# A change to a kernel

A Trainium2 kernel in raw Bass. Each change is traced through the code before it is run; then its result is given, and at the end why.

## The inputs

The reference program's inputs, by name, type and shape:

~~~text
x: float32 [1, 256, 512]
ctx_2048: float32 [1, 4096, 512]
L0_xattn_wq: float32 [512, 512]
L0_xattn_bq: float32 [512]
L0_xattn_wkv: float32 [1024, 512]
L0_xattn_bkv: float32 [1024]
L0_xattn_wp: float32 [512, 512]
L0_xattn_bp: float32 [512]
L0_attn_weight_qkv: float32 [3072, 512]
L0_attn_weight_proj: float32 [512, 2048]
L0_ffn_w_gate_up: float32 [4096, 512]
L0_ffn_w_down: float32 [512, 2048]
~~~

## The kernel

This version passes the check below. Parts that the changes do not touch are left out, as marked.

~~~python
from contextlib import ExitStack
import numpy as np
import concourse.bass as bass
from concourse import mybir
F32 = mybir.dt.float32
F32R = mybir.dt.float32r
BF16 = mybir.dt.bfloat16
ALU = mybir.AluOpType
ACT = mybir.ActivationFunctionType
AX = mybir.AxisListType
P = 128
N = 256
NT = N // P
# ... lines 14 to 27 left out
XSCALE = float(DH) ** -0.5
NKV = 4
QPG = 4
# ... lines 31 to 36 stand in the diff
EPS = 1e-5
CTX0 = 2
NCTX = M // D
# ... lines 40 to 42 left out
FF0 = SQ0 + 2 * NKV
FF_UNITS = 4
NSTREAM = FF0 + 3 * FF_UNITS
class Order:
    def __init__(self, eng, sem):
        self.eng, self.sem, self.base, self.n, self.start = eng, sem, 0, 0, 0
    def step(self, instruction):
        instruction.then_inc(self.sem, 1)
        self.n += 1
        self.eng.wait_ge(self.sem, self.base + self.n)
    def enter(self, done_before, i, steps):
        self.base, self.n, self.steps = done_before + i * steps, 0, steps
    def leave(self, done_before, iterations):
        assert self.n == self.steps, (self.n, self.steps)
        self.base, self.n = done_before + iterations * self.steps, 0
def positive(value):
    return not isinstance(value, int) or value > 0
def wait(eng, sem, value):
    if positive(value):
        eng.wait_ge(sem, value)
def perceiver(nc, x_in, stream, wq_in, wp_in, bias_cols, bias_rows, out):
    with ExitStack() as ctx:
        def sem(name):
            return ctx.enter_context(nc.semaphore(name))
        def sb(name, shape, dt, scope=None):
            return (scope or ctx).enter_context(nc.sbuf_tensor(name, shape, dt))
# ... lines 69 to 82 left out
        ident = sb("ident", [P, P], F32)
# ... lines 84 to 93 left out
        tok_inv = sb("tok_inv", [P, NT], F32)
        m_part = sb("m_part", [P, CHUNKS, NT], F32)
        neg_m = sb("neg_m", [P, NT], F32)
# ... lines 97 to 103 stand in the diff
        with ExitStack() as ab:
            v_all = sb("v_all", [P, H, MT, DH], F32, ab)
            with ExitStack() as prep:
# ... lines 107 to 137 left out
        with ExitStack() as cd:
            f_ring.append(sb("f_ring2", [P, KT, D], F32, cd))
            h_ring.append(sb("h_ring2", [P, KT, D], F32R, cd))
            l_ring.append(sb("l_ring2", [P, KT, D], F32R, cd))
            xt_h = sb("xt_h", [P, KT, N], F32R, cd)
            xt_l = sb("xt_l", [P, KT, N], F32R, cd)
# ... lines 144 to 150 stand in the diff
                vs_l = sb("vs_l", [P, NT, NKV * HD], F32R, c)
                vg_h = sb("vg_h", [P, NT, HD], F32R, c)
# ... lines 153 to 161 stand in the diff
                gate = sb("gate", [P, 2, D], F32, d)
                hid = sb("hid", [P, 2, D], F32, d)
                ht_h = sb("ht_h", [P, KT, N], F32R, d)
                ht_l = sb("ht_l", [P, KT, N], F32R, d)
        ps = ctx.enter_context(nc.psum_tensor("ps", [P, 8, 512], F32))
        def bank(i):
            return ps[:, i, :]
# ... lines 169 to 177 left out
        piece_h, piece_l, wv_loaded = sem("piece_h"), sem("piece_l"), sem("wv_loaded")
        x_loaded, rows_loaded, w_loaded = sem("x_loaded"), sem("rows_loaded"), [sem("w_loaded0"), sem("w_loaded1")]
        biases_loaded = sem("biases_loaded")
# ... lines 181 to 187 stand in the diff
        q_done, qh_ready, ql_ready = sem("q_done"), sem("qh_ready"), sem("ql_ready")
        q_stored = sem("q_stored")
        v_done, v_evac = sem("v_done"), sem("v_evac")
# ... lines 191 to 202 left out
        ot_evac, merge_done, o_done = sem("ot_evac"), sem("merge_done"), sem("o_done")
        proj_done = sem("proj_done")
# ... lines 205 to 211 stand in the diff
        pp_done = sem("pp_done")
        gu_done, gate_ready, hid_ready = sem("gu_done"), sem("gate_ready"), sem("hid_ready")
# ... lines 214 to 222 left out
        def high(act, s, which, loads):
            act.wait_ge(f_loaded[which], 16 * loads)
            nc.scalar.copy(h_ring[which][:], f_ring[which][:]).then_inc(h_ready, 1)
        def low(dve, s, which):
# ... lines 227 to 232 stand in the diff
        def wait_piece(eng, kt, piece, chunk, n):
            if kt < KT - 1:
# ... lines 235 to 237 left out
        def three_pass(out_ap, lh, ll, rh, rl, start, stop):
            nc.tensor.matmul(out_ap, lh, rh, start=start, stop=False)
            nc.tensor.matmul(out_ap, lh, rl, start=False, stop=False)
            return nc.tensor.matmul(out_ap, ll, rh, start=False, stop=stop)
        def row_statistics(order, t):
            order.step(nc.vector.bn_stats(stats[:, t, :], x_cur[:, t, :]))
            order.step(nc.vector.bn_aggr(mean_var[:, t, :], stats[:, t, :]))
            nc.vector.tensor_scalar_add(var_eps[:, t:t + 1], mean_var[:, t, 1:2], EPS).then_inc(var_ready, 1)
        def normalize_rows(dve, nth):
            for t in range(NT):
                dve.wait_ge(rstd_ready, NT * nth + t + 1)
                nc.vector.tensor_scalar(x_hat[:, t, :], x_cur[:, t, :], mean_var[:, t, 0:1], rstd[:, t:t + 1],
                                        ALU.subtract, ALU.mult).then_inc(xhat_ready, 1)
        def quantize(order, values, biggest, scale, inverse, tiles):
            order.step(nc.vector.tensor_reduce(biggest, values, axis=AX.X, op=ALU.max,
                                               apply_absolute_value=True))
            scales(order, biggest, scale, inverse)
            for t in range(tiles):
                order.step(nc.vector.tensor_scalar(values[:, t, :], values[:, t, :], inverse[:, t:t + 1],
                                                   MAGIC, ALU.mult, ALU.add))
            order.step(nc.vector.tensor_scalar(values, values, MAGIC, QMAX, ALU.subtract, ALU.min))
        def scales(order, biggest, scale, inverse):
            order.step(nc.vector.tensor_scalar(scale, biggest, 1.0 / QMAX, QMIN_SCALE, ALU.mult, ALU.max))
            order.step(nc.vector.reciprocal(inverse, scale))
        def quantize_tokens(order, values, tok_q, heads_maxima=None):
            order.step(nc.vector.tensor_reduce(amax[:], values[:] if heads_maxima is None else heads_maxima[:],
                                               axis=AX.X, op=ALU.max, apply_absolute_value=True))
            scales(order, amax[:], tok_s[:], tok_inv[:])
            for t in range(NT):
                order.step(nc.vector.tensor_scalar(values[:, t, :], values[:, t, :], tok_inv[:, t:t + 1],
                                                   MAGIC, ALU.mult, ALU.add))
                order.step(nc.vector.tensor_scalar(values[:, t, :], values[:, t, :], MAGIC, QMAX,
                                                   ALU.subtract, ALU.min))
                nc.vector.tensor_scalar_max(tok_q[:, t, :], values[:, t, :], -QMAX).then_inc(quant_ready, 1)
        def transpose_tokens(t, tok_q):
            to = bank(4 + t).bitcast(BF16).rearrange("p (k n) -> p k n", n=P)
            for kt in range(KT):
                last = nc.tensor.transpose(to[:, kt, :], tok_q[:, t, kt * P:(kt + 1) * P], ident_b[:])
            return last
        def is_last(g):
            return isinstance(g, int) and g == NKV - 1
        def is_last_unit(u):
            return isinstance(u, int) and u == FF_UNITS - 1
        def needs_third(u):
            return not isinstance(u, int) or u + 2 < FF_UNITS
        @block.sync
        def _(sp):
# ... lines 285 to 301 left out
            def load_q(to, done, h):
                for r, src in enumerate((qh_dram, qh_dram, ql_dram)):
                    sp.dma_start(to[r * DH:(r + 1) * DH, :].bitcast(F32), src[bass.ts(h, DH), :]).then_inc(done, 16)
# ... lines 305 to 385 left out
            with sp.Fori(1, FF_UNITS) as u:
                for k, which in enumerate((2, 0, 1)):
# ... lines 388 to 394 left out
        def _(pool):
            order = Order(pool, pool_order)
# ... lines 397 to 401 left out
            order.step(nc.gpsimd.memset(minus_half[:], -0.5))
            for tile in (ident, ident_b, pick):
                order.step(nc.gpsimd.memset(tile[:], 0.0))
            nc.gpsimd.memset(ones[:], 1.0).then_inc(consts_ready, 1)
            for tile in (ident, ident_b):
                nc.gpsimd.affine_select(out=tile[:], in_=tile[:], compare_op=ALU.not_equal, fill=1.0, base=0,
                                        pattern=[[-1, P]], channel_multiplier=1).then_inc(consts_ready, 1)
            for first in range(0, P, DH):
                order.step(nc.gpsimd.affine_select(out=pick[:, 0:DH], in_=pick[:, 0:DH], compare_op=ALU.not_equal,
                                                   fill=1.0, base=-first, pattern=[[-1, DH]], channel_multiplier=1))
                order.step(nc.gpsimd.affine_select(out=pick[:, DH:DH + 1], in_=pick[:, DH:DH + 1],
                                                   compare_op=ALU.not_equal, fill=1.0, base=-first,
                                                   pattern=[[-1, 1]], channel_multiplier=1))
# ... lines 415 to 422 left out
            def sum_chunks(h, p):
                for n, c in enumerate(SUM_CHUNKS[1:]):
                    pool.wait_ge(exp_done, 8 * h + c + 1)
                    if n == 0:
                        wait(pool, sums_used, h - 1)
                    else:
                        pool.wait_ge(sums_done, NSUMS * h + n)
                    nc.gpsimd.tensor_tensor(p_sum[:, p, :], p_ring[:, 0, :] if n == 0 else p_sum[:, p, :],
                                            p_ring[:, c % 4, :], ALU.add).then_inc(sums_done, 1)
# ... lines 432 to 436 left out
                sum_chunks(2 * i, 0)
                sum_chunks(2 * i + 1, 1)
# ... lines 439 to 445 stand in the diff
                wait(pool, av_done, 4 * g)
                nc.gpsimd.tensor_copy(vg_h[:], vs_h[:, :, bass.ts(g, HD)].bitcast(F32)).then_inc(vg_ready, 1)
                nc.gpsimd.tensor_copy(vg_l[:], vs_l[:, :, bass.ts(g, HD)].bitcast(F32)).then_inc(vg_ready, 1)
            def low_part(s, w):
                pool.wait_ge(h_ready, s + 1)
                nc.gpsimd.tensor_tensor(l_ring[w][:], f_ring[w][:], h_ring[w][:].bitcast(F32),
                                        ALU.subtract).then_inc(l_ready, 1)
            copy_group(0)
            with pool.Fori(0, NKV - 1) as g:
# ... lines 455 to 460 left out
        def _(act):
            for kt in range(KT):
                act.wait_ge(piece_loaded[kt], 32)
                for raw, h, _ in first_pieces(kt):
                    nc.scalar.copy(h, raw).then_inc(piece_h if kt < KT - 1 else h_ready, 1)
# ... lines 466 to 474 left out
            def evacuate_tokens(transposed_before, tok_t):
                for t in range(NT):
                    act.wait_ge(tr_done, transposed_before + t + 1)
                    nc.scalar.copy(tok_t[:, :, t * P:(t + 1) * P], bank(4 + t).bitcast(BF16).rearrange(
                        "p (k n) -> p k n", n=P)[:, 0:KT, :]).then_inc(tr_evac, 1)
            def evacuate_transposed(count, banks, to):
                act.wait_ge(tr_done, count)
                for i, b in enumerate(banks):
                    per = KT // len(banks)
                    nc.scalar.copy(to[:, per * i:per * (i + 1), :].rearrange("p k n -> p (k n)"),
                                   bank(b).bitcast(BF16)).then_inc(tr_evac, 1)
            def context_chunk(i, k):
                c = 2 * i + k
                first, second = (isinstance(i, int) and c == n for n in range(2))
                if not first:
                    act.wait_ge(v_done, 4 * c)
                    high(act, c + 3, 1 - k, i + 1)
                for g in range(KT):
                    act.wait_ge(k_done, 4 * c + g + 1)
                    wait(act, k_stored[g], 32 * c)
                    nc.scalar.activation(kh_buf[:, g, :], bank(g % 2), ACT.Identity,
                                         bias=biases[:, KT + g:KT + g + 1]).then_inc(kh_evac, 1)
                    if first and g == 1:
                        act.wait_ge(wv_loaded, 16)
                        nc.scalar.copy(wkv_h[1][:], wkv_raw[:, 1]).then_inc(h_ready, 1)
                if first:
# ... lines 501 to 504 left out
                for mt in range(4):
# ... lines 506 to 508 left out
                    nc.scalar.copy(v_all[:, :, 4 * c + mt, :],
                                   bank(2 + mt % 2).rearrange("p (h d) -> p h d", d=DH)).then_inc(v_evac, 1)
                if second:
                    act.wait_ge(row_done, 1)
                    nc.scalar.copy(swp_row[:], bank(5)).then_inc(row_evac, 1)
                    act.wait_ge(row_done, 2)
                    nc.scalar.copy(sx_row[:], bank(6)[:, 0:N]).then_inc(row_evac, 1)
# ... lines 516 to 520 left out
            def evacuate_output(h):
                act.wait_ge(sums_used, h + 1)
                nc.scalar.copy(o_t[:], bank(6)).then_inc(ot_evac, 1)
            def exponentials(h, first=False):
                for c in range(CHUNKS):
                    if c == 1 and not first:
                        evacuate_output(h - 1)
                    act.wait_ge(s_done, 8 * h + c + 1)
                    wait(act, pv_done, 8 * h + c - 3)
                    summed = SUMS_BEFORE[c]
                    if summed is not None:
                        wait(act, sums_done, NSUMS * h + summed)
                    nc.scalar.activation(p_ring[:, c % 4, :], ps[:, 2 * (c % 2):2 * (c % 2) + 2, :].rearrange(
                        "p b n -> p (b n)"), ACT.Exp, scale=XSCALE).then_inc(exp_done, 1)
            exponentials(0, first=True)
# ... lines 536 to 541 left out
            def normalized_high(nth):
                for u in range(2):
                    act.wait_ge(xt_done, 2 * nth + u + 1)
                    nc.scalar.copy(xt_h[:, 2 * u:2 * u + 2, :].rearrange("p k n -> p (k n)"),
                                   bank(6 + u)).then_inc(xth_ready, 1)
            def flat(ap):
                return ap.rearrange("p a n -> p (a n)")
            normalized_high(0)
            for u in range(2):
                act.wait_ge(lin_done, 1 + u)
                nc.scalar.copy(flat(kt_h[:, 2 * u:2 * u + 2, :]), bank(4 + u)).then_inc(linh_ready, 1)
            high(act, SQ0, 0, uses(SQ0))
            for t in range(NT):
# ... lines 555 to 575 stand in the diff
                def half_high(w, half):
                    if half == 0:
                        act.wait_ge(f_loaded[w], 16 * (g + SQ0 // 2 + w))
                    at = slice(half * KT // 2, (half + 1) * KT // 2)
                    ins = nc.scalar.copy(h_ring[w][:, at, :], f_ring[w][:, at, :])
                    if half == 1:
                        ins.then_inc(h_ready, 1)
# ... lines 583 to 589 stand in the diff
                exponential(2, g)
# ... lines 591 to 606 stand in the diff
                    half_high(1, 0)
                else:
                    high(act, FF0, 2, uses(FF0))
                transposed_high(3)
                output_high(2)
# ... lines 612 to 624 stand in the diff
            group(NKV - 1)
            act.wait_ge(pp_done, NT * NKV)
            high(act, FF0 + 2, 1, uses(FF0 + 2))
            normalized_high(1)
            def silu(u, v):
                act.wait_ge(gu_done, 4 * u + 2 * v + 1)
                wait(act, hid_ready, 2 * u + v - 1)
                nc.scalar.activation(gate[:, v, :], bank(v), ACT.Silu).then_inc(gate_ready, 1)
            def hidden_high(u, v):
                act.wait_ge(hid_ready, 2 * u + v + 1)
                if v == 0:
                    wait(act, down_done, NT * u)
                nc.scalar.copy(flat(ht_h[:, 2 * v:2 * v + 2, :]), hid[:, v, :]).then_inc(hth_ready, 1)
# ... lines 638 to 659 left out
        def _(dve):
            order = Order(dve, dve_order)
            for kt in range(KT):
                for n, (raw, h, l) in enumerate(first_pieces(kt)):
                    wait_piece(dve, kt, piece_h, h_ready, n + 1)
                    nc.vector.tensor_tensor(l, raw, h.bitcast(F32), ALU.subtract).then_inc(
# ... lines 666 to 674 left out
            def weight_and_token_rows():
                dve.wait_ge(consts_ready, 3)
                for o in range(KT):
                    nc.vector.tensor_scalar(diag[:, o, :], ident[:], wp_s[:, o:o + 1], None,
                                            ALU.mult).then_inc(diag_ready, 1)
                dve.wait_ge(row_done, 1)
                for t in range(NT):
                    nc.vector.tensor_scalar(diag[:, t, :], ident[:], tok_s[:, t:t + 1], None,
                                            ALU.mult).then_inc(diag_ready, 1)
            def split_queries():
                dve.wait_ge(row_evac, 2)
                for g in range(KT):
                    dve.wait_ge(q_done, g // 2 + 1)
                    at = slice((g % 2) * N, (g % 2 + 1) * N)
                    order.step(nc.vector.scalar_tensor_tensor(
                        out=q_f, in0=bank(7 if g < 2 else 4)[:, at], scalar=wq_s[:, g:g + 1], in1=sx_row[:],
                        op0=ALU.mult, op1=ALU.mult))
                    nc.vector.tensor_scalar(qh_buf[:, g, :].bitcast(F32R), q_f, biases[:, g:g + 1], None,
                                            ALU.add).then_inc(qh_ready, 1)
                    dve.wait_ge(qh_ready, g + 1)
                    nc.vector.scalar_tensor_tensor(out=ql_buf[:, g, :].bitcast(F32R), in0=q_f, scalar=biases[:, g:g + 1],
                                                   in1=qh_buf[:, g, :], op0=ALU.add,
                                                   op1=ALU.subtract).then_inc(ql_ready, 1)
                    dve.wait_ge(ql_ready, g + 1)
            def k_low(c, g):
                dve.wait_ge(kh_evac, 4 * c + g + 1)
                nc.vector.scalar_tensor_tensor(out=kl_buf[:, g, :], in0=bank(g % 2),
                                               scalar=biases[:, KT + g:KT + g + 1],
                                               in1=kh_buf[:, g, :].bitcast(F32), op0=ALU.add,
                                               op1=ALU.subtract).then_inc(kl_evac, 1)
# ... lines 705 to 707 left out
            nc.vector.tensor_tensor(wkv_l[1][:], wkv_raw[:, 1], wkv_h[1][:].bitcast(F32),
                                    ALU.subtract).then_inc(l_ready, 1)
# ... lines 710 to 732 left out
            def chunk_maxima(h, first, last, mc0=0):
                for j in range(first, last):
                    dve.wait_ge(max_done, 16 * h + 2 * mc0 + j + 1)
                    nc.vector.reduce_max(m_part[:, mc0 + j // NT, j % NT:j % NT + 1], bank(4 + j % 2),
                                         AX.X).then_inc(max_read, 1)
# ... lines 738 to 750 left out
            def negate_maximum(h):
# ... lines 752 to 754 left out
                order.step(nc.vector.tensor_reduce(neg_hl[:, :, 0].bitcast(F32R),
                                                   m_part[:].rearrange("p c t -> p t c"), axis=AX.X, op=ALU.max,
                                                   negate=True))
                for t in range(NT):
                    nc.vector.tensor_scalar(neg_hl[:, t, 1:2], neg_m[:, t:t + 1], neg_hl[:, t, 0:1], None,
                                            ALU.subtract).then_inc(negm_ready, 1)
# ... lines 761 to 764 left out
            def normalize_output(h):
                dve.wait_ge(merge_done, h + 1)
                order.step(nc.vector.reciprocal(r_den[:], bank(7).rearrange("p (t c) -> p t c", c=64)[:, 0:NT, DH]))
                for t in range(NT):
                    nc.vector.scalar_tensor_tensor(out=o_all[:, t, bass.ts(h, DH)], in0=bank(7)[:, 64 * t:64 * t + DH],
                                                   scalar=r_den[:, t:t + 1], in1=bv_row[:, bass.ts(h, DH)],
                                                   op0=ALU.mult, op1=ALU.add).then_inc(o_done, 1)
            def output_maximum(h):
                dve.wait_ge(o_done, NT * h + NT)
                order.step(nc.vector.tensor_reduce(a_part[:, :, h], o_all[:, :, bass.ts(h, DH)], axis=AX.X,
# ... lines 775 to 779 left out
            def head(h, p, next_ones=4):
                first = isinstance(h, int) and h == 0
                if next_ones is not None:
                    chunk_maxima(h + 1, 4, 12)
                if not first:
# ... lines 785 to 788 left out
                if not first:
# ... lines 790 to 794 left out
            with dve.Fori(0, H // 2 - 2) as i:
                order.enter(4, i, 8)
                head(2 * i + 1, 1)
                head(2 * i + 2, 0)
                order.leave(4, H // 2 - 2)
# ... lines 800 to 806 left out
            for t in range(NT):
                dve.wait_ge(proj_done, t + 1)
                order.step(nc.vector.scalar_tensor_tensor(out=x_hat[:, t, :], in0=bank(t), scalar=tok_s[:, t:t + 1],
                                                          in1=swp_row[:], op0=ALU.mult, op1=ALU.mult))
                order.step(nc.vector.tensor_tensor(x_cur[:, t, :], x_cur[:, t, :], x_hat[:, t, :], ALU.add))
                row_statistics(order, t)
            normalize_rows(dve, 1)
            def flat(ap):
                return ap.rearrange("p a n -> p (a n)")
            def low_of(to, whole, high_part, done):
                nc.vector.tensor_tensor(to, whole, high_part.bitcast(F32), ALU.subtract).then_inc(done, 1)
            def normalized_low(nth):
                for u in range(2):
                    dve.wait_ge(xth_ready, 2 * nth + u + 1)
                    low_of(flat(xt_l[:, 2 * u:2 * u + 2, :]), bank(6 + u), flat(xt_h[:, 2 * u:2 * u + 2, :]),
                           xtl_ready)
            normalized_low(0)
            for u in range(2):
                dve.wait_ge(linh_ready, 1 + u)
                low_of(flat(kt_l[:, 2 * u:2 * u + 2, :]), bank(4 + u), flat(kt_h[:, 2 * u:2 * u + 2, :]), linl_ready)
            low(dve, SQ0, 0)
            for t in range(NT):
# ... lines 829 to 903 stand in the diff
                row_statistics(order, t)
            normalize_rows(dve, 2)
# ... lines 906 to 909 left out
            def hidden(u, v):
                dve.wait_ge(gate_ready, 2 * u + v + 1)
                dve.wait_ge(gu_done, 4 * u + 2 * v + 2)
                nc.vector.tensor_tensor(hid[:, v, :], gate[:, v, :], bank(2 + v), ALU.mult).then_inc(hid_ready, 1)
            def hidden_low(u, v):
                dve.wait_ge(hth_ready, 2 * u + v + 1)
                low_of(flat(ht_l[:, 2 * v:2 * v + 2, :]), hid[:, v, :], flat(ht_h[:, 2 * v:2 * v + 2, :]),
# ... lines 917 to 935 left out
            for t in range(NT):
                dve.wait_ge(down_done, NT * (FF_UNITS - 1) + t + 1)
                nc.vector.tensor_tensor(x_cur[:, t, :], x_cur[:, t, :], bank(4 + t), ALU.add).then_inc(down_added, 1)
        @block.tensor
        def _(pe):
            def at128(t):
                return slice(t * P, (t + 1) * P)
# ... lines 943 to 945 left out
            def transpose_weights(which, banks):
                for kt in range(KT):
                    to = bank(banks[kt // 2]).bitcast(BF16)
                    for ot in range(KT):
                        last = nc.tensor.transpose(to[:, (kt % 2) * D + ot * P:(kt % 2) * D + (ot + 1) * P],
                                                   w_q[which][:, ot, at128(kt)], ident_b[:])
# ... lines 952 to 964 left out
            def project_queries():
# ... lines 966 to 972 left out
                for g in range(KT):
                    to = bank(7 if g < 2 else 4)[:, (g % 2) * N:(g % 2 + 1) * N]
                    for kt in range(KT):
                        last = nc.tensor.matmul(to, wq_t[:, kt, at128(g)], in_t[:, kt, :], start=kt == 0,
# ... lines 977 to 979 left out
            def maximum_tile(j, to, k_at, p, before):
                wait(pe, max_read, before - 1)
# ... lines 982 to 990 left out
            def context_chunk(i, k):
                c = 2 * i + k
                first, second, last_one = (isinstance(i, int) and c == n for n in (0, 1, NCTX - 1))
                if not first:
                    split_chunk(c + CTX0)
                for g in range(KT):
                    wait(pe, kl_evac, 4 * c + g - 1)
# ... lines 998 to 1008 left out
                for mt in range(4):
                    if second and mt == 3:
                        transpose_wp()
                    wait(pe, v_evac, 4 * c + mt - 1)
# ... lines 1013 to 1040 left out
            def maximum_rows(h):
                pe.wait_ge(negm_ready, NT * h + NT)
                wait(pe, o_done, NT * h - NT)
# ... lines 1044 to 1055 left out
            def scores(h, p, loads, c):
# ... lines 1057 to 1061 left out
                wait(pe, exp_done, 8 * h + c - 1)
# ... lines 1063 to 1067 left out
            def values(h, p, loads, c):
                pe.wait_ge(exp_done, 8 * h + c + 1)
                if c == 0:
                    pe.wait_ge(vh_loaded[p], 16 * loads)
                    wait(pe, ot_evac, h)
# ... lines 1073 to 1081 left out
            def denominators(probabilities):
                for k in range(4):
                    last = nc.tensor.matmul(bank(6)[k * DH:(k + 1) * DH, N:2 * N], ones_col[:],
                                            probabilities[:, k * N:(k + 1) * N], start=False, stop=False,
                                            skip_group_check=True)
                return last
            def head(h, p, loads, next_loads, after_loads, first=False):
                for i in range(4):
# ... lines 1090 to 1102 left out
                    if i == 1 and not first:
# ... lines 1104 to 1109 left out
                    elif not first:
# ... lines 1111 to 1115 left out
            head(0, 0, 1, 1, 2, first=True)
# ... lines 1117 to 1129 left out
            for t in range(NT):
                pe.wait_ge(tr_evac, 7 + t)
                for kt in range(KT):
                    last = nc.tensor.matmul(bank(t), out_t[:, kt, at128(t)], wp_t[:, kt, :], start=kt == 0,
                                            stop=kt == KT - 1)
                last.then_inc(proj_done, 1)
            def transpose_normalized(nth):
                for t in range(NT):
                    pe.wait_ge(xhat_ready, NT * nth + t + 1)
                    for kt in range(KT):
                        last = nc.tensor.transpose(
                            bank(6 + kt // 2)[:, (kt % 2) * N + t * P:(kt % 2) * N + (t + 1) * P],
                            x_hat[:, t, at128(kt)], ident[:])
                        if t == NT - 1 and kt % 2 == 1:
                            last.then_inc(xt_done, 1)
            def project_to_columns(w, u, to, after_norm=None):
                for v in range(2):
                    for kt in range(KT):
                        if after_norm is not None and v == 0 and kt % 2 == 0:
                            pe.wait_ge(xtl_ready, 2 * after_norm + kt // 2 + 1)
                        last = three_pass(to[:, v * N:(v + 1) * N], h_ring[w][:, kt, at128(2 * u + v)],
                                          l_ring[w][:, kt, at128(2 * u + v)], xt_h[:, kt, :], xt_l[:, kt, :],
# ... lines 1152 to 1158 left out
            for t in range(NT):
                pe.wait_ge(linl_ready, t + 1)
                for kt in range(KT):
                    last = three_pass(bank(4 + t), xt_h[:, kt, at128(t)], xt_l[:, kt, at128(t)],
                                      h_ring[1][:, kt, :], l_ring[1][:, kt, :], kt == 0, kt == KT - 1)
                last.then_inc(lin_done, 1)
            split_chunk(SQ0)
            for u in range(2):
                pe.wait_ge(linl_ready, 3 + u)
# ... lines 1168 to 1177 stand in the diff
                def next_query(u):
                    pe.wait_ge(linl_ready, 2 * g + 5 + u)
                    if u == 0:
                        split_chunk(2 * g + SQ0 + 1)
                    project_to_columns(1, u, bank(4 + u)).then_inc(lin_done, 1)
# ... lines 1183 to 1201 stand in the diff
                                      l_ring[w][:, j, :], first and j == 0, stop)
                def project_head(j):
# ... lines 1204 to 1208 left out
                if first:
# ... lines 1210 to 1212 left out
                if not first:
# ... lines 1214 to 1216 left out
                    if more:
# ... lines 1218 to 1221 left out
                if more:
# ... lines 1223 to 1225 left out
                if more:
# ... lines 1227 to 1231 left out
                if more:
# ... lines 1233 to 1236 left out
                if more:
# ... lines 1238 to 1252 left out
            with nc.tensor.Fori(1, NKV - 1) as g:
                group(g)
            group(NKV - 1)
            transpose_normalized(2)
            def gate_and_up(u, v, s, w, after_norm=None):
                split_chunk(s)
                wait(pe, hid_ready, 2 * u + v - 1)
                for q in range(2):
                    project_to_columns(w, q, bank(2 * q + v), after_norm if q == 0 else None).then_inc(gu_done, 1)
            def unit(u):
# ... lines 1263 to 1267 left out
                for half in range(2):
                    pe.wait_ge(htl_ready, 2 * u + half + 1)
                    for t in range(NT):
                        for kt in (2 * half, 2 * half + 1):
                            last = three_pass(bank(4 + t), ht_h[:, kt, at128(t)], ht_l[:, kt, at128(t)],
                                              h_ring[w][:, kt, :], l_ring[w][:, kt, :],
                                              isinstance(u, int) and u == 0 and kt == 0,
# ... lines 1275 to 1330 left out
~~~

## The check

Each version is built for the chip and then run in the instruction-level simulator with its race detector on. The run must end, and the outputs must be finite and agree with the reference within bounds. A version can fail by a data race, a semaphore race, a deadlock, NaN or inf, wrong values, a read of memory that it has not written, or a refusal by the build. The simulator fills memory that was never written with NaN and refuses most reads of bytes that still belong to an earlier tile.

## Change 1, to the kernel above

~~~diff
--- before.py
+++ after.py
@@ -31,6 +31,7 @@
 HD = 128
 SSCALE = float(HD) ** -0.5
 MASKED = -3.0e38
+BLOCKS = NT * (NT + 1) // 2
 MAGIC = 12582912.0
 QMAX = 127.0
 QMIN_SCALE = 1e-8
@@ -97,7 +98,6 @@
         neg_hl = sb("neg_hl", [P, NT, 2], F32)
         r_den = sb("r_den", [P, NT], F32)
         a_part = sb("a_part", [P, NT, H], F32)
-        s_max = sb("s_max", [P, 2, NT], F32)
         s_bias = sb("s_bias", [P, 2, NT], F32)
         s_sum = sb("s_sum", [P, 2, NT], F32)
         s_inv = sb("s_inv", [P, 2, NT], F32)
@@ -144,7 +144,9 @@
             out_q = sb("out_q", [P, NT, D], BF16, cd)
             out_t = sb("out_t", [P, KT, N], BF16, cd)
             with ExitStack() as c:
-                mask = sb("mask", [P, NT, N], F32, c)
+                mask = sb("mask", [P, P], F32, c)
+                mask_r = sb("mask_r", [P, P], F32R, c)
+                ident_r = sb("ident_r", [P, P], F32R, c)
                 kt_h = sb("kt_h", [P, NKV, N], F32R, c)
                 kt_l = sb("kt_l", [P, NKV, N], F32R, c)
                 vs_h = sb("vs_h", [P, NT, NKV * HD], F32R, c)
@@ -153,9 +155,9 @@
                 vg_l = sb("vg_l", [P, NT, HD], F32R, c)
                 qt_h = sb("qt_h", [P, QPG, N], F32R, c)
                 qt_l = sb("qt_l", [P, QPG, N], F32R, c)
-                probs = sb("probs", [P, 2, NT, N], F32, c)
-                pt_h = sb("pt_h", [P, 2, NT, N], F32R, c)
-                pt_l = sb("pt_l", [P, 2, NT, N], F32R, c)
+                probs = sb("probs", [P, 2, BLOCKS * P], F32, c)
+                pt_h = sb("pt_h", [P, 2, BLOCKS * P], F32R, c)
+                pt_l = sb("pt_l", [P, 2, BLOCKS * P], F32R, c)
                 ot_h = sb("ot_h", [P, QPG, N], F32R, c)
                 ot_l = sb("ot_l", [P, QPG, N], F32R, c)
             with ExitStack() as d:
@@ -181,7 +183,7 @@
         w_used = sem("w_used")
         consts_ready = sem("consts_ready")
         pool_order, dve_order = sem("pool_order"), sem("dve_order")
-        dve_order_b, dve_order_c, dve_order_d = sem("dve_order_b"), sem("dve_order_c"), sem("dve_order_d")
+        dve_order_b, dve_order_c = sem("dve_order_b"), sem("dve_order_c")
         var_ready, rstd_ready = sem("var_ready"), sem("rstd_ready")
         quant_ready, tr_done, tr_evac = sem("quant_ready"), sem("tr_done"), sem("tr_evac")
         diag_ready, row_done, row_evac = sem("diag_ready"), sem("row_done"), sem("row_evac")
@@ -205,7 +207,8 @@
         xhat_ready, xt_done, xth_ready, xtl_ready = sem("xhat_ready"), sem("xt_done"), sem("xth_ready"), sem("xtl_ready")
         mask_ready = sem("mask_ready")
         lin_done, linh_ready, linl_ready = sem("lin_done"), sem("linh_ready"), sem("linl_ready")
-        sc_done, sc_read, bias_ready = sem("sc_done"), sem("sc_read"), sem("bias_ready")
+        sc_done, bias_ready, inv_ready = sem("sc_done"), sem("bias_ready"), sem("inv_ready")
+        mask_rounded = sem("mask_rounded")
         pe_ready, pn_ready = sem("pe_ready"), sem("pn_ready")
         pt_done, pth_ready, ptl_ready = sem("pt_done"), sem("pth_ready"), sem("ptl_ready")
         vg_ready, av_done, oth_ready, otl_ready = sem("vg_ready"), sem("av_done"), sem("oth_ready"), sem("otl_ready")
@@ -227,6 +230,8 @@
             dve.wait_ge(h_ready, s + 1)
             nc.vector.tensor_tensor(l_ring[which][:], f_ring[which][:], h_ring[which][:].bitcast(F32),
                                     ALU.subtract).then_inc(l_ready, 1)
+        def seen_keys(st):
+            return slice(st * P, st * P + (st + 1) * P)
         def first_pieces(kt):
             return ((wkv_raw[:, 0, kt, :], wkv_h[0][:, kt, :], wkv_l[0][:, kt, :]),
                     (f_ring[0][:, kt, :], h_ring[0][:, kt, :], l_ring[0][:, kt, :]))
@@ -439,7 +444,7 @@
             pool.wait_ge(o_done, NT * H)
             order.step(nc.gpsimd.memset(mask[:], 0.0))
             nc.gpsimd.affine_select(out=mask[:], in_=mask[:], compare_op=ALU.is_ge, fill=MASKED, base=0,
-                                    pattern=[[P, NT], [-1, N]], channel_multiplier=1).then_inc(mask_ready, 1)
+                                    pattern=[[-1, P]], channel_multiplier=1).then_inc(mask_ready, 1)
             inverse_roots(1)
             pool.wait_ge(linl_ready, 4)
             def copy_group(g):
@@ -555,21 +560,30 @@
                 act.wait_ge(lin_done, 3 + t)
                 nc.scalar.copy(vs_h[:, t, :], bank(4 + t)).then_inc(linh_ready, 1)
             high(act, SQ0 + 1, 1, uses(SQ0 + 1))
+            def scaled_query(u):
+                nc.scalar.activation(flat(qt_h[:, 2 * u:2 * u + 2, :]), bank(4 + u), ACT.Copy,
+                                     scale=SSCALE).then_inc(linh_ready, 1)
             for u in range(2):
                 act.wait_ge(lin_done, 5 + u)
-                nc.scalar.copy(flat(qt_h[:, 2 * u:2 * u + 2, :]), bank(4 + u)).then_inc(linh_ready, 1)
+                scaled_query(u)
             def exponential(j, g):
-                act.wait_ge(bias_ready, 4 * g + j + 1)
+                wait(act, pt_done, 4 * g + j - 1)
                 for st in range(NT):
-                    nc.scalar.activation(probs[:, j % 2, st, :], probs[:, j % 2, st, :], ACT.Exp,
-                                         bias=s_bias[:, j % 2, st:st + 1], scale=SSCALE,
+                    act.wait_ge(bias_ready, 8 * g + 2 * j + st + 1)
+                    nc.scalar.activation(probs[:, j % 2, seen_keys(st)], bank(j % 2)[:, seen_keys(st)], ACT.Exp,
+                                         bias=s_bias[:, j % 2, st:st + 1],
                                          accum_out=s_sum[:, j % 2, st:st + 1]).then_inc(pe_ready, 1)
+            def normalize(j, g):
+                act.wait_ge(inv_ready, 4 * g + j + 1)
+                for st in range(NT):
+                    nc.scalar.activation(probs[:, j % 2, seen_keys(st)], probs[:, j % 2, seen_keys(st)], ACT.Copy,
+                                         scale=s_inv[:, j % 2, st:st + 1]).then_inc(pn_ready, 1)
             def group(g):
                 first, more = isinstance(g, int) and g == 0, not is_last(g)
                 def transposed_high(j):
                     act.wait_ge(pt_done, 4 * g + j + 1)
                     wait(act, av_done, 4 * g + j - 1)
-                    nc.scalar.copy(flat(pt_h[:, j % 2]), bank(2)).then_inc(pth_ready, 1)
+                    nc.scalar.copy(pt_h[:, j % 2, :], bank(2)[:, 0:BLOCKS * P]).then_inc(pth_ready, 1)
                 def output_high(j):
                     act.wait_ge(av_done, 4 * g + j + 1)
                     nc.scalar.copy(ot_h[:, j, :], bank(3)[:, 0:N]).then_inc(oth_ready, 1)
@@ -583,7 +597,7 @@
                 def next_query(u):
                     act.wait_ge(lin_done, 2 * g + 7 + u)
                     act.wait_ge(sc_done, 4 * g + 2 * u + 2)
-                    nc.scalar.copy(flat(qt_h[:, 2 * u:2 * u + 2, :]), bank(4 + u)).then_inc(linh_ready, 1)
+                    scaled_query(u)
                 if first:
                     next_query(0)
                 transposed_high(0)
@@ -591,16 +605,20 @@
                 wait(act, pp_done, NT * g)
                 if more and not first:
                     half_high(0, 0)
+                normalize(2, g)
+                if more and not first:
                     half_high(0, 1)
                     next_query(0)
                 transposed_high(1)
                 output_high(0)
                 if first:
                     half_high(0, 0)
-                    half_high(0, 1)
                 exponential(3, g)
                 if more:
                     next_query(1)
+                normalize(3, g)
+                if first:
+                    half_high(0, 1)
                 transposed_high(2)
                 output_high(1)
                 if more:
@@ -612,13 +630,17 @@
                 if more:
                     exponential(0, g + 1)
                     half_high(1, 1)
+                    normalize(0, g + 1)
                 output_high(3)
                 if more:
                     exponential(1, g + 1)
+                    normalize(1, g + 1)
                 else:
                     high(act, FF0 + 1, 0, uses(FF0 + 1))
             for j in range(2):
                 exponential(j, 0)
+            for j in range(2):
+                normalize(j, 0)
             group(0)
             with act.Fori(1, NKV - 1) as g:
                 group(g)
@@ -829,75 +851,70 @@
                 dve.wait_ge(linh_ready, 3 + t)
                 low_of(vs_l[:, t, :], bank(4 + t), vs_h[:, t, :], linl_ready)
             low(dve, SQ0 + 1, 1)
+            def scaled_query_low(u):
+                nc.vector.scalar_tensor_tensor(out=flat(qt_l[:, 2 * u:2 * u + 2, :]), in0=bank(4 + u), scalar=SSCALE,
+                                               in1=flat(qt_h[:, 2 * u:2 * u + 2, :]).bitcast(F32), op0=ALU.mult,
+                                               op1=ALU.subtract).then_inc(linl_ready, 1)
+            nc.vector.tensor_copy(ident_r[:], ident[:]).then_inc(mask_rounded, 1)
+            dve.wait_ge(mask_ready, 1)
+            nc.vector.tensor_copy(mask_r[:], mask[:]).then_inc(mask_rounded, 1)
             for u in range(2):
                 dve.wait_ge(linh_ready, 5 + u)
-                low_of(flat(qt_l[:, 2 * u:2 * u + 2, :]), bank(4 + u), flat(qt_h[:, 2 * u:2 * u + 2, :]), linl_ready)
-            dve.wait_ge(mask_ready, 1)
-            order = Order(dve, dve_order_c)
-            def mask_and_maximum(j, g):
+                scaled_query_low(u)
+            def maximum(j, g):
                 dve.wait_ge(sc_done, 4 * g + j + 1)
-                wait(dve, pt_done, 4 * g + j - 1)
-                nc.vector.tensor_tensor(probs[:, j % 2], bank(j % 2).rearrange("p (t n) -> p t n", n=N),
-                                        mask[:], ALU.add).then_inc(sc_read, 1)
-                dve.wait_ge(sc_read, 4 * g + j + 1)
-                order.step(nc.vector.tensor_reduce(s_max[:, j % 2, :], probs[:, j % 2], axis=AX.X, op=ALU.max,
-                                                   negate=True))
-                nc.vector.tensor_scalar_mul(s_bias[:, j % 2, :], s_max[:, j % 2, :], SSCALE).then_inc(bias_ready, 1)
-            def normalize(j, g):
+                for st in range(NT):
+                    nc.vector.tensor_reduce(s_bias[:, j % 2, st:st + 1], bank(j % 2)[:, seen_keys(st)], axis=AX.X,
+                                            op=ALU.max, negate=True).then_inc(bias_ready, 1)
+            def invert(j, g):
                 dve.wait_ge(pe_ready, 8 * g + 2 * j + 2)
-                order.step(nc.vector.reciprocal(s_inv[:, j % 2, :], s_sum[:, j % 2, :]))
-                for st in range(NT):
-                    nc.vector.tensor_scalar(probs[:, j % 2, st, :], probs[:, j % 2, st, :],
-                                            s_inv[:, j % 2, st:st + 1], None, ALU.mult).then_inc(pn_ready, 1)
+                wait(dve, pn_ready, 8 * g + 2 * j - 2)
+                nc.vector.reciprocal(s_inv[:, j % 2, :], s_sum[:, j % 2, :]).then_inc(inv_ready, 1)
             def group(g):
                 first, more = isinstance(g, int) and g == 0, not is_last(g)
                 def transposed_low(j):
                     dve.wait_ge(pth_ready, 4 * g + j + 1)
-                    low_of(flat(pt_l[:, j % 2]), bank(2), flat(pt_h[:, j % 2]), ptl_ready)
+                    low_of(pt_l[:, j % 2, :], bank(2)[:, 0:BLOCKS * P], pt_h[:, j % 2, :], ptl_ready)
                 def output_low(j):
                     dve.wait_ge(oth_ready, 4 * g + j + 1)
                     low_of(ot_l[:, j, :], bank(3)[:, 0:N], ot_h[:, j, :], otl_ready)
                 def next_query(u):
                     dve.wait_ge(linh_ready, 2 * g + 7 + u)
-                    low_of(flat(qt_l[:, 2 * u:2 * u + 2, :]), bank(4 + u), flat(qt_h[:, 2 * u:2 * u + 2, :]),
-                           linl_ready)
+                    scaled_query_low(u)
                 if first:
                     next_query(0)
                 transposed_low(0)
-                mask_and_maximum(2, g)
-                normalize(2, g)
+                maximum(2, g)
+                invert(2, g)
                 if more and not first:
                     next_query(0)
                 transposed_low(1)
-                mask_and_maximum(3, g)
+                maximum(3, g)
                 output_low(0)
-                normalize(3, g)
                 if more:
                     next_query(1)
+                invert(3, g)
                 transposed_low(2)
                 output_low(1)
                 if more:
-                    mask_and_maximum(0, g + 1)
+                    maximum(0, g + 1)
                 transposed_low(3)
                 output_low(2)
                 if more:
-                    mask_and_maximum(1, g + 1)
+                    invert(0, g + 1)
+                    maximum(1, g + 1)
                 output_low(3)
                 if more:
-                    normalize(0, g + 1)
-                    normalize(1, g + 1)
+                    invert(1, g + 1)
             for j in range(2):
-                mask_and_maximum(j, 0)
+                maximum(j, 0)
             for j in range(2):
-                normalize(j, 0)
+                invert(j, 0)
             group(0)
-            before = order.n
             with dve.Fori(1, NKV - 1) as g:
-                order.enter(before - 8, g, 8)
                 group(g)
-                order.leave(before - 8, NKV - 1)
             group(NKV - 1)
-            order = Order(dve, dve_order_d)
+            order = Order(dve, dve_order_c)
             for t in range(NT):
                 dve.wait_ge(pp_done, NT * (NKV - 1) + t + 1)
                 order.step(nc.vector.tensor_tensor(x_cur[:, t, :], x_cur[:, t, :], bank(6 + t), ALU.add))
@@ -1168,10 +1185,15 @@
                 project_to_columns(0, u, bank(4 + u)).then_inc(lin_done, 1)
             def scores(j, g):
                 pe.wait_ge(linl_ready, 2 * g + 5 + j // 2)
-                wait(pe, sc_read, 4 * g + j - 1)
+                wait(pe, pe_ready, 8 * g + 2 * j - 2)
+                if isinstance(g, int) and g == 0 and j == 0:
+                    pe.wait_ge(mask_rounded, 2)
                 for st in range(NT):
-                    last = three_pass(bank(j % 2)[:, st * N:(st + 1) * N], qt_h[:, j, at128(st)],
-                                      qt_l[:, j, at128(st)], kt_h[:, g, :], kt_l[:, g, :], True, True)
+                    to = bank(j % 2)[:, seen_keys(st)]
+                    three_pass(to, qt_h[:, j, at128(st)], qt_l[:, j, at128(st)], kt_h[:, g, 0:(st + 1) * P],
+                               kt_l[:, g, 0:(st + 1) * P], True, True)
+                    last = nc.tensor.matmul(to[:, st * P:(st + 1) * P], ident_r[:], mask_r[:], start=False, stop=True,
+                                            skip_group_check=True)
                 last.then_inc(sc_done, 1)
             def group(g):
                 first, more = isinstance(g, int) and g == 0, not is_last(g)
@@ -1183,19 +1205,21 @@
                 def transpose_probs(j):
                     pe.wait_ge(pn_ready, 8 * g + 2 * j + 2)
                     wait(pe, ptl_ready, 4 * g + j)
-                    for tt in range(NT):
-                        for st in range(NT):
-                            last = nc.tensor.transpose(bank(2)[:, tt * N + st * P:tt * N + (st + 1) * P],
-                                                       probs[:, j % 2, st, at128(tt)], ident[:])
+                    for n, (tt, st) in enumerate(((0, 0), (0, 1), (1, 1))):
+                        last = nc.tensor.transpose(bank(2)[:, at128(n)], probs[:, j % 2, seen_keys(st)][:, at128(tt)],
+                                                   ident[:])
                     last.then_inc(pt_done, 1)
                 def values(j):
                     pe.wait_ge(ptl_ready, 4 * g + j + 1)
                     wait(pe, otl_ready, 4 * g + j)
                     if j == 0:
                         pe.wait_ge(vg_ready, 2 * g + 2)
-                    for tt in range(NT):
-                        last = three_pass(bank(3)[:, 0:N], vg_h[:, tt, :], vg_l[:, tt, :], pt_h[:, j % 2, tt, :],
-                                          pt_l[:, j % 2, tt, :], tt == 0, tt == NT - 1)
+                    three_pass(bank(3)[:, 0:N], vg_h[:, 0, :], vg_l[:, 0, :], pt_h[:, j % 2, 0:N], pt_l[:, j % 2, 0:N],
+                               True, True)
+                    pairs = ((vg_h, pt_h), (vg_h, pt_l), (vg_l, pt_h))
+                    for n, (v, pt) in enumerate(pairs):
+                        last = nc.tensor.matmul(bank(3)[:, P:N], v[:, 1, :], pt[:, j % 2, N:BLOCKS * P], start=False,
+                                                stop=n == 2, skip_group_check=True)
                     last.then_inc(av_done, 1)
                 def projection(t, j, w, stop=False):
                     return three_pass(bank(6 + t), ot_h[:, j, at128(t)], ot_l[:, j, at128(t)], h_ring[w][:, j, :],
~~~

### Trace

1. The diff in order.
- Constants and buffers: `BLOCKS` = 3. `s_max` goes. `mask` becomes [P,P]; `mask_r` and `ident_r` are new F32R tiles. `probs`, `pt_h` and `pt_l` become [P,2,384].
- Semaphores: `dve_order_d` and `sc_read` go; `inv_ready` and `mask_rounded` come. `seen_keys` is new.
- Pool: the mask pattern becomes one triangle.
- ACT: `scaled_query`, `exponential` from banks 0/1, `normalize`, a 384-column `transposed_high`, and a new order.
- DVE: `scaled_query_low`, two copies, `maximum`, `invert`, and a new order.
- PE: causal `scores` plus a mask matmul, three transposes, and split `values`.

2. Space and overlays. The old mask took 2048 B per partition. The three new tiles take 3 × 512 = 1536 B, and `probs`, `pt_h` and `pt_l` each fall from 4096 to 3072 B, so scope `c` shrinks. Is a moved tile written while an older tile is still read? `mask` follows `o_done` NT*H. `ident_r` follows DVE's waits on `proj_done` and `linh_ready`, so all heads are complete. `probs` is first written by ACT after `sc_done`, later still. Scope `d` starts with `gate`, written after `gu_done`, and PE issues that after every read of `mask_r` and `kt_*`. The Trainium skill's TensorE page says matmuls complete in program order. These close.

3. Mask values. `pattern=[[-1, P]]` with `channel_multiplier=1` keeps 0 where p - n >= 0 and fills -3e38 elsewhere. `ident_r.T @ mask_r` gives mask[m,n]. Rounding -3e38 to F32R stays finite, as do the products with 0 and 1. `ident` was awaited by `dve.wait_ge(consts_ready, 3)`. The copies increment `mask_rounded` twice, and PE waits for 2 before the first score. Both tiles are written under their own names before being read.

4. Score columns. st=0: `seen_keys` 0:128, keys 0:128, mask on 0:128. st=1: 128:384, keys 0:256, mask on bank columns 256:384, which are keys 128:256. Does the second `start=True` damage st=0? It clears written-bits over the bank and leaves the data, as the Trainium skill's PSUM page states, and nothing more is added to st=0. Each mask matmul follows its own three passes, so its bits are set and it adds. `skip_group_check=True` covers the closed group.

5. Scaling. `qt_h` is SSCALE*q rounded; `qt_l` is q*SSCALE minus `qt_h`, with one PSUM and one SBUF input, which is legal. The exponent is x - max with `negate=True` and no further scale. Masked entries are near -3e38 and give exp 0. The diagonal is always visible, so each sum is at least about 1 and no inverse is infinite. `ACT.Copy` with a [P,1] scale uses the ordinary per-partition scale operand.

6. Semaphore counts. `maximum` adds 2 to `bias_ready` per head; `exponential` waits 8g+2j+st+1. At g=0, j=0 that is 1 then 2; at g=1, j=2 it is 13 then 14; at g=3, j=3 it is 31 then 32, the total. `invert` waits for `pe_ready` 8g+2j+2, both sums. `normalize` waits for `inv_ready` 4g+j+1, and PE for `pn_ready` 8g+2j+2. All producers run in head order.

7. Reuse. Score bank: `scores(j)` waits for `pe_ready` 8g+2j-2, exactly the end of exponential(j-2), whose reads follow both maxima. For g=1, j=0 that is 6, head 2 of group 0. `probs`: exponential(j) waits for `pt_done` 4g+j-1, the transpose of head j-2. `s_sum` is covered too, since that transpose needed `pn_ready`, hence `inv_ready`. `s_bias`: maximum(j) follows `sc_done`(j), hence `pe_ready`(j-2). `s_inv`: `wait(dve, pn_ready, 8g+2j-2)` covers both reads by head j-2.

8. Transposes and values. Bank 2 gets (0,0) at 0:128, (0,1) at 128:256 and (1,1) at 256:384. `pt[0:N]` is key tile 0 for both token tiles; `pt[N:384]` is key tile 1 for token tile 1. `values` writes 0:256 with `vg[:,0]`, then adds three products onto 128:256, where bits are set. The sum is complete, and ACT and DVE read only the 384 written columns of bank 2.

9. Deadlock. In a middle group ACT runs exponential(2), the `pp_done` wait, half_high(0,0), normalize(2), half_high(0,1), next_query(0), transposed_high(1). Does normalize(2) behind `pp_done` close a cycle? transpose_probs(2) already needs `ptl_ready` 4g+2, from transposed_low(1), which needs transposed_high(1), formerly also behind that wait. DVE runs maximum(2), invert(2), next_query(0), matching ACT. For head 3, ACT has next_query(1) then normalize(3), and DVE next_query(1) then invert(3). transpose_probs(3) needs transposed_low(2), which stood behind next_query(1) before. At the tail DVE has maximum(0,g+1), invert(0), maximum(1); ACT has exponential(0), normalize(0), exponential(1). No cycle appears. PE's exact order in `group` is left out, but it is unchanged.

10. Bank sharing. After DVE's reduce of st=0 increments `bias_ready`, ACT may read `bank(j % 2)[:, 0:128]` while DVE reduces `bank(j % 2)[:, 128:384]`. Does anything order them? Nothing does: ACT's first wait needs only the first increment. The columns are disjoint and both are reads, so no value can change by memory order. The Trainium skill's PSUM page counts read against read in one bank and quadrant as a collision on silicon. The check is a simulator with a race detector, and whether it counts two reads is not settled by the printed lines. The point stays open as the main risk.

11. Removed order steps. No DVE instruction reads a fresh DVE result unguarded: the inverse follows `pe_ready`, and the copies read tiles of Pool. The last phase takes `dve_order_c`, no longer used earlier. Nothing printed still names `s_max`, `sc_read` or `dve_order_d`.

12. Weighing. Values, counts, reuse and progress all close. The riskiest access is ACT's read of a score bank beside DVE's second maximum. Ordering against PE's writes is closed by `wait(pe, pe_ready, 8 * g + 2 * j - 2)`, and only two reads stay unordered. The likelier forecast is a pass, with a bank conflict as the main alternative.

Verdict before the run: it passes the check (chance of passing: 64 in 100).

### Result

The version failed with a data race.

~~~text
PsumBankConflict: PSUM bank conflict (core 0): Activation READ(ps) and the earlier DVE READ(ps) both use PSUM bank 0, partitions 0-31, and nothing orders them: the earlier instruction is DVE instruction #550 and engine Activation is only synchronized with DVE instructions through #549.
Prior Instruction I-2237 : DVE TensorReduce out=[dt.float32@s_bias_set+1:[[4, 128], [1, 1]]] in=[dt.float32@ps_set+128:[[4096, 128], [1, 256]]] op=AluOpType.max axis=AxisListType.X negate=True  update:S[bias_ready]++1
Current Instruction I-1155 : ACT Activation wait:S[bias_ready]>=1 out=[dt.float32@probs_set:[[768, 128], [1, 128]], dt.float32@s_sum_set:[[4, 128], [1, 1]]] in=[dt.float32@ps_set:[[4096, 128], [1, 128]], dt.float32@s_bias_set:[[4, 128], [1, 1]], 1, 0] func=ActivationFunctionType.Exp  update:S[pe_ready]++1
~~~

## Trying a fix

Step 10 found this overlap. DVE #550 is the 256-column reduce at `ps_set+128`. ACT's 128-column read waits only for `bias_ready>=1`, covering #549. The changed `exponential` wait permits this; before its first bank read it must count both reduces: 8g+2j+2.

~~~diff
--- before.py
+++ after.py
@@ -569,6 +569,6 @@
             def exponential(j, g):
                 wait(act, pt_done, 4 * g + j - 1)
+                act.wait_ge(bias_ready, 8 * g + 2 * j + 2)
                 for st in range(NT):
-                    act.wait_ge(bias_ready, 8 * g + 2 * j + st + 1)
                     nc.scalar.activation(probs[:, j % 2, seen_keys(st)], bank(j % 2)[:, seen_keys(st)], ACT.Exp,
                                          bias=s_bias[:, j % 2, st:st + 1],
~~~

Both maxima of a head now precede either ACT read of its score bank, and the next score write still follows both exponentials. The count is 2 for the first head and 32 for the last, within the increments made. The two reduces are adjacent and need nothing from that head's exponentials, so no cycle is added. The shared banks 2 to 5 already have ordered readers. A hidden fault or a left-out line is the remaining risk. Chance of passing: 85 in 100.

The patched version passed the check.

The run confirms that one wait for both reduces removes the conflict and that no second fault or deadlock shows in the check; the patched version was not run on a chip. The patch cures the fault. It gives up only the overlap of the first exponential with the second maximum of the same head. A single increment on the second reduce, with the counts changed to one per head, would be another place to mend; that form was not run.

## Why change 1 failed

The deciding rule is in the message and in the Trainium skill's page on PSUM: two engines must not access one bank in the same 32-partition quadrant at once, disjoint columns and read against read included. Before the change DVE alone read the score bank, and ACT's `exponential` read `probs` in SBUF.

A chip would be harmed where the two reads overlap: that page reports status 1004 and mostly wrong data in colliding reads. Overlap is likely, since the second reduce follows directly while the first increment releases ACT; this timing was not run.

The trace in hindsight. Step 10 found the exact pair and asked "Does anything order them? Nothing does". It then said that whether the checker "counts two reads is not settled by the printed lines", and step 12 turned that into a forecast of a pass. The Trainium skill's PSUM page, which step 10 itself cited, counts that pair as a collision, and the check is for code built for the chip. That was enough to forecast a failure by a PSUM bank conflict. The clause "no value can change by memory order" also misleads, because the page says that colliding readers mostly get wrong data.

Step 6 checked the same waits for their counts only. Step 7's clause on `exponential`, "whose reads follow both maxima", is false for st=0: that read follows only the first maximum. Its conclusion for the score bank still holds, because the st=1 read waits for the second. In the patched version the clause is true of both reads.

To carry over. When one wait for a whole PSUM bank is split into waits per slice, check that the engine which signals has no later access to that bank still unordered. Disjoint columns and reads on both sides do not excuse unordered accesses by two engines to one bank and quadrant.
